# A change to a kernel

A Trainium2 kernel in Tile for eight cores. Each change is traced through the code before it is run; then its result is given, and at the end why.

## The inputs

From the reference program:

~~~python
kernel_name = 'mk_seq_postln_d2_jaxref_r8_15b184'
~~~

The reference program's inputs, by name, type and shape, before any split over the cores:

~~~text
L0_attn_x: bfloat16 [4, 1024, 128]
L0_attn_Wqkv: bfloat16 [384, 128]
L0_attn_Wout: bfloat16 [128, 128]
L0_ffn_Wg: bfloat16 [8, 128]
L0_ffn_W1: bfloat16 [8, 256, 128]
L0_ffn_W2: bfloat16 [8, 256, 128]
L0_ffn_W3: bfloat16 [8, 128, 256]
L1_attn_w_qkv: bfloat16 [384, 128]
L1_attn_w_out: bfloat16 [128, 128]
L1_attn_b_out: bfloat16 [128]
L1_ffn_rW1: bfloat16 [128, 256]
L1_ffn_rb1: bfloat16 [256]
L1_ffn_rW2: bfloat16 [256, 4]
L1_ffn_rb2: bfloat16 [4]
L1_ffn_We1: bfloat16 [4, 128, 512]
L1_ffn_be1: bfloat16 [4, 512]
L1_ffn_We2: bfloat16 [4, 512, 128]
L1_ffn_be2: bfloat16 [4, 128]
~~~

## The kernel

This version passes the check below.

~~~python
import contextlib
import numpy as np
import ml_dtypes
import concourse.bass as bass
from concourse import mybir
BF = mybir.dt.bfloat16
F32 = mybir.dt.float32
U32 = mybir.dt.uint32
AF = mybir.ActivationFunctionType
ALU = mybir.AluOpType
GROUPS = [list(range(8))]
NC_ = 4
W = 128
SCALE = 1.0 / float(np.sqrt(8.0))
EXP_LO = float(np.exp(-10.0))
EXP_HI = float(np.exp(10.0))
EPS = 1e-5
NS = 3
VSTRIDE = 512
def input_shard_spec():
    chip = ("core_a", "core_b", "hbm")
    return {
        "L0_attn_x": (("core_a", "core_b"), None, None),
        "L0_ffn_W1": (chip, None, None),
        "L0_ffn_W2": (chip, None, None),
        "L0_ffn_W3": (chip, None, None),
    }
def _perm():
    src = np.zeros(128, np.int64)
    for g in range(4):
        for i in range(4):
            for d in range(8):
                src[32 * i + 8 * g + d] = (4 * g + i) * 8 + d
    return src
def _const_bf16():
    src = _perm()
    cols = []
    cols.append(np.eye(128, dtype=np.float32))
    pr = np.zeros((128, 128), np.float32)
    ps = np.zeros((128, 128), np.float32)
    for r in range(128):
        pr[src[r], r] = 1.0
        ps[src[r ^ 1], r] = 1.0
    cols += [pr, ps]
    gm = np.zeros((128, 2, 4), np.float32)
    blk = np.zeros((128, 4, 4, 4, 8), np.float32)
    for g in range(4):
        blk[:, g, :, g, :] = 1.0
        for i in range(4):
            gm[32 * i + 8 * g : 32 * i + 8 * g + 8, i % 2, g] = 1.0
    cols += [blk.reshape(128, 512), gm.reshape(128, 8)]
    k = np.arange(128)
    tok = 2 * (k % 64) + k // 64
    u = np.arange(64)
    for p in range(2):
        cols.append((tok[:, None] <= 2 * u[None, :] + p).astype(np.float32))
    return np.concatenate(cols, axis=1).astype(ml_dtypes.bfloat16)
def _rope_tables():
    inv = 1.0 / 10000.0 ** (np.arange(0, 8, 2, dtype=np.float32) / 8)
    rope = np.zeros((2, 128, 2, 2, 512), np.float32)
    for p in range(2):
        for side, par in enumerate((p, 1 - p)):
            t = (2 * np.arange(512) + par).astype(np.float32)
            f = np.outer(t, inv).astype(np.float32)
            for r in range(128):
                d = r % 8
                rope[p, r, 0, side] = np.cos(f[:, d // 2])
                rope[p, r, 1, side] = np.sin(f[:, d // 2]) * (-1.0 if d % 2 == 0 else 1.0)
    return rope
def kernel(tc, ins, outs):
    nc = tc.nc
    out = outs[0]
    x = ins["L0_attn_x"]
    cb_d = nc.inline_tensor(_const_bf16(), name="cbf")
    rope_d = nc.inline_tensor(_rope_tables(), name="crope")
    ENG = mybir.EngineType
    with contextlib.ExitStack() as es:
        es.enter_context(nc.allow_low_precision("bf16 operands"))
        es.enter_context(nc.allow_non_contiguous_dma("weights"))
        cp = es.enter_context(tc.sbuf_pool(name="const", bufs=1))
        wp = es.enter_context(tc.sbuf_pool(name="work", bufs=2))
        pp = es.enter_context(tc.sbuf_pool(name="probs", bufs=8))
        ps_s = es.enter_context(tc.psum_pool(name="ps_s", bufs=2))
        ps_o = es.enter_context(tc.psum_pool(name="ps_o", bufs=1))
        ps_m = es.enter_context(tc.psum_pool(name="ps_m", bufs=3))
        def ct(shape, dt, name):
            return cp.tile(shape, dt, name=name)
        def wt(shape, dt, tag, bufs=None):
            if bufs is None:
                return wp.tile(shape, dt, name=tag, tag=tag)
            return wp.tile(shape, dt, name=tag, tag=tag, bufs=bufs)
        def mt(shape, dt=F32):
            return ps_m.tile(shape, dt, name="m", tag="m")
        xa = ct([128, 4, 2, 128], BF, "xa")
        nc.sync.dma_start(out=xa[:], in_=x[0].rearrange("(j u two) c -> u j two c", two=2, u=128))
        cb = ct([128, cb_d.shape[1]], BF, "cb")
        nc.scalar.dma_start(out=cb[:], in_=cb_d[:, :])
        wq0 = ct([128, 3, 128], BF, "wq0")
        nc.sync.dma_start(out=wq0[:], in_=ins["L0_attn_Wqkv"][:, :].rearrange("(a p) c -> p a c", p=128))
        w12n = ct([128, 2, 2, 128], BF, "w12n")
        w3n = ct([128, 256], BF, "w3n")
        nc.scalar.dma_start(out=w12n[:, 0], in_=ins["L0_ffn_W1"].rearrange("e (p a) c -> p (e a) c", a=2))
        nc.scalar.dma_start(out=w12n[:, 1], in_=ins["L0_ffn_W2"].rearrange("e (p a) c -> p (e a) c", a=2))
        nc.sync.dma_start(out=w3n[:], in_=ins["L0_ffn_W3"].rearrange("e d f -> d (e f)"))
        wo0 = ct([128, 128], BF, "wo0")
        nc.sync.dma_start(out=wo0[:], in_=ins["L0_attn_Wout"][:, :])
        wgn = ct([8, 128], BF, "wgn")
        nc.sync.dma_start(out=wgn[:], in_=ins["L0_ffn_Wg"][:, :])
        wq1 = ct([128, 3, 128], BF, "wq1")
        nc.sync.dma_start(out=wq1[:], in_=ins["L1_attn_w_qkv"][:, :].rearrange("(a p) c -> p a c", p=128))
        wo1 = ct([128, 128], BF, "wo1")
        nc.sync.dma_start(out=wo1[:], in_=ins["L1_attn_w_out"][:, :])
        rope_t = ct([128, 2, 2, 512], F32, "rope")
        par_sp = nc.sync.partition_id() % 2
        nc.sync.dma_start(out=rope_t[:], in_=rope_d[bass.ds(par_sp, 1)].rearrange("o r z s t -> r (o z) s t"))
        bo1 = ct([1, 128], BF, "bo1")
        nc.sync.dma_start(out=bo1[:], in_=ins["L1_attn_b_out"][:].unsqueeze(0))
        rw1 = ct([128, 256], BF, "rw1")
        nc.sync.dma_start(out=rw1[:], in_=ins["L1_ffn_rW1"][:, :])
        rw2 = ct([128, 2, 4], BF, "rw2")
        nc.sync.dma_start(out=rw2[:], in_=ins["L1_ffn_rW2"][:, :].rearrange("(a p) e -> p a e", p=128))
        rb1 = ct([2, 128], BF, "rb1")
        nc.sync.dma_start(out=rb1[:], in_=ins["L1_ffn_rb1"][:].rearrange("(a p) -> a p", p=128))
        rb2 = ct([1, 4], BF, "rb2")
        nc.sync.dma_start(out=rb2[:], in_=ins["L1_ffn_rb2"][:].unsqueeze(0))
        we1 = ct([128, 4, 512], BF, "we1")
        nc.sync.dma_start(out=we1[:], in_=ins["L1_ffn_We1"].rearrange("e d h -> d e h"))
        we2 = ct([128, 4, 4, 128], BF, "we2")
        nc.sync.dma_start(out=we2[:], in_=ins["L1_ffn_We2"].rearrange("e (p a) d -> p e a d", a=4))
        be1 = ct([4, 512], BF, "be1")
        nc.sync.dma_start(out=be1[:], in_=ins["L1_ffn_be1"][:, :])
        be2 = ct([1, 4, 128], BF, "be2")
        nc.sync.dma_start(out=be2[:], in_=ins["L1_ffn_be2"][:, :].unsqueeze(0))
        va0 = ct([128, 8 * VSTRIDE + 32], BF, "va0")
        va1 = ct([128, 8 * VSTRIDE + 32], BF, "va1")
        nc.vector.memset(va0[:].bitcast(U32), 0)
        ident = cb[:, 0:128]
        permr = cb[:, 128:256]
        perms = cb[:, 256:384]
        ones_g = cb[:, 384:896].rearrange("p (g m) -> p g m", g=4)
        pid_v = nc.vector.partition_id()
        par_v = pid_v % 2
        gm = ct([128, 8], F32, "gm")
        nc.vector.tensor_copy(gm[:], cb[:, 896:904])
        mask = ct([128, 64], BF, "mask")
        nc.vector.tensor_copy(mask[:], cb[:, 904:1032].rearrange("p (t u) -> p t u", t=2)[:, bass.ds(par_v, 1), :].rearrange("p o u -> p (o u)"))
        gmb = ct([128, 8, W], BF, "gmb")
        nc.gpsimd.tensor_copy(gmb[:], cb[:, 896:904].unsqueeze(2).broadcast_to([128, 8, W]))
        ebase = ct([128, 8], F32, "ebase")
        nc.gpsimd.memset(ebase[:], float(np.e))
        identf = ct([128, 128], F32, "identf")
        nc.gpsimd.tensor_copy(identf[:], ident)
        ones1 = ct([1, 128], BF, "ones1")
        nc.gpsimd.memset(ones1[:], 1.0)
        ones1f = ct([1, 128], F32, "ones1f")
        nc.gpsimd.memset(ones1f[:], 1.0)
        mhalf = ct([128, 2], F32, "mhalf")
        nc.gpsimd.memset(mhalf[:], -0.5)
        iota = ct([128, 8], F32, "iota")
        for e in range(8):
            nc.gpsimd.memset(iota[:, e : e + 1], float(e))
        def v_block(va, kb):
            f = va[:, VSTRIDE * kb : VSTRIDE * kb + 544].rearrange("p (g r) -> p g r", r=136)
            return f[:, :, 0:128].rearrange("p g (i h) -> p g i h", h=32)[:, :, :, 0:8]
        def va_of(va, kb, g):
            return va[:, VSTRIDE * kb + 128 * g : VSTRIDE * kb + 128 * g + 128]
        es.enter_context(tc.manual_schedule(engines={ENG.PE, ENG.Activation}))
        xT = ct([128, 8, 2, 64], BF, "xT")
        for j2 in range(2):
            t = mt([128, 2, 2, 2, 64], BF)
            for j in range(2):
                for two in range(2):
                    nc.tensor.transpose(t[:, j, :, two, :], xa[:, 2 * j2 + j, two, :], ident)
            dst = xT[:, 4 * j2 : 4 * j2 + 4].rearrange("p k t u -> p (k t u)")
            s = t[:].rearrange("p j h t u -> p (j h t u)")
            if j2 == 0:
                nc.vector.tensor_copy(dst, s)
            else:
                nc.scalar.copy(dst, s)
        wT0 = ct([128, 3, 128], BF, "wT0")
        t = mt([128, 3, 128], BF)
        for a in range(3):
            nc.tensor.transpose(t[:, a, :], wq0[:, a, :], permr)
        nc.vector.tensor_copy(wT0[:], t[:])
        xoT = ct([128, 512], BF, "xoT")
        nc.vector.tensor_copy(
            xoT[:].rearrange("p (k u) -> p k u", u=64),
            xT[:, :, bass.ds(par_v, 1), :].rearrange("p k o u -> p k (o u)"),
        )
        kT0 = [ct([128, 512], BF, f"kT0_{h}") for h in range(2)]
        qm0 = [ct([128, 8, 128], BF, f"qm0_{c}") for c in range(4)]
        def k_proj(h, eng):
            t = mt([128, 512])
            nc.tensor.matmul(t[:], lhsT=wT0[:, 1, :], rhs=xT[:, 4 * h : 4 * h + 4].rearrange("p k t u -> p (k t u)"), start=True, stop=True)
            if eng == "a":
                nc.scalar.copy(kT0[h][:], t[:])
            else:
                nc.vector.tensor_copy(kT0[h][:], t[:])
        def q_mask(c):
            nc.vector.tensor_tensor(
                qm0[c][:], q0s[:, 128 * c : 128 * c + 128].unsqueeze(1).broadcast_to([128, 8, W]),
                cb[:, 896:904].unsqueeze(2).broadcast_to([128, 8, W]), ALU.mult,
            )
        def v_proj(k4):
            t = mt([128, 4, 128])
            for k in range(4):
                kb = 4 * k4 + k
                nc.tensor.matmul(t[:, k, :], lhsT=xT[:, kb].rearrange("p t u -> p (t u)"), rhs=wT0[:, 2, :], start=True, stop=True)
            for k in range(4):
                nc.vector.tensor_copy(v_block(va0, 4 * k4 + k), t[:, k, :].rearrange("p (i g d) -> p g i d", i=4, g=4))
        def q_mask_pool(c):
            for k in range(0, 8, 2):
                nc.gpsimd.tensor_tensor(
                    qm0[c][:, k : k + 2], q0s[:, 128 * c : 128 * c + 128].unsqueeze(1).broadcast_to([128, 2, W]),
                    gmb[:, k : k + 2], ALU.mult,
                )
                yield
        k_proj(0, "a")
        qps = mt([128, 512])
        nc.tensor.matmul(qps[:], lhsT=wT0[:, 0, :], rhs=xoT[:], start=True, stop=True)
        q0s = ct([128, 512], BF, "q0s")
        nc.vector.tensor_copy(q0s[:], qps[:])
        q_mask(0)
        for c in range(1, 4):
            for _ in q_mask_pool(c):
                pass
        wmine = ct([128, 6, 128], BF, "wmine")
        t = mt([128, 6, 128], BF)
        for z in range(2):
            for a in range(2):
                nc.tensor.transpose(t[:, 2 * z + a, :], w12n[:, z, a, :], ident)
        for a in range(2):
            nc.tensor.transpose(t[:, 4 + a, :], w3n[:].rearrange("d (p a) -> d a p", a=2)[:, a, :], ident)
        nc.scalar.copy(wmine[:], t[:])
        wall = ct([128, 8, 6, 128], BF, "wall")
        with tc.collective(replica_groups=GROUPS, shared_outs=[wall[:]], sems=1) as cc:
            (recv,) = cc.sems
            inc = cc.remote_dma_broadcast_einops(wall[:], wmine[:], remote_sem=recv, repeat="R p z f -> S p R z f")
            cc.wait_inc(recv, inc, acquire=[wall[:]])
        v_proj(0)
        def startup_rest():
            yield
            k_proj(1, "v")
            yield
            v_proj(1)
            yield
        Wt = {}
        def wbuild():
            wo0p = ct([128, 128], BF, "wo0p")
            nc.gpsimd.tensor_copy(
                wo0p[:].rearrange("p (i g d) -> p i g d", i=4, g=4),
                wo0[:].rearrange("p (g i d) -> p i g d", i=4, g=4),
            )
            Wt["woT0"] = ct([128, 128], BF, "woT0")
            t = mt([128, 136], BF)
            nc.tensor.transpose(t[:, 0:128], wo0p[:], ident)
            nc.tensor.transpose(t[:, 128:136], wgn[:], ident[0:8, 0:8])
            nc.vector.tensor_copy(Wt["woT0"][:], t[:, 0:128])
            Wt["wgT"] = ct([128, 8], F32, "wgT")
            nc.vector.tensor_copy(Wt["wgT"][:], t[:, 128:136])
            yield
        def wbuild1():
            for k in range(4):
                n = (8 * VSTRIDE + 32) // 4
                nc.gpsimd.memset(va1[:, n * k : n * k + n].bitcast(U32), 0)
            wo1p = ct([128, 128], BF, "wo1p")
            nc.gpsimd.tensor_copy(
                wo1p[:].rearrange("p (i g d) -> p i g d", i=4, g=4),
                wo1[:].rearrange("p (g i d) -> p i g d", i=4, g=4),
            )
            Wt["wT1"] = ct([128, 5, 128], BF, "wT1")
            t = mt([128, 6, 128], BF)
            for n, (a, pm) in enumerate(((0, permr), (0, perms), (1, permr), (1, perms), (2, permr))):
                nc.tensor.transpose(t[:, n, :], wq1[:, a, :], pm)
            nc.tensor.transpose(t[:, 5, :], wo1p[:], ident)
            nc.scalar.copy(Wt["wT1"][:], t[:, 0:5, :])
            Wt["woT1"] = ct([128, 128], BF, "woT1")
            nc.vector.tensor_copy(Wt["woT1"][:], t[:, 5, :])
            yield
        def wconv():
            Wt["rw1f"] = ct([128, 256], F32, "rw1f")
            nc.gpsimd.tensor_copy(Wt["rw1f"][:], rw1[:])
            Wt["rw2f"] = ct([128, 2, 4], F32, "rw2f")
            nc.gpsimd.tensor_copy(Wt["rw2f"][:], rw2[:])
            yield
        def wbuild2():
            t = mt([128, 24], BF)
            nc.tensor.transpose(t[:, 0:2], rb1[:], ident[0:2, 0:2])
            for a in range(4):
                nc.tensor.transpose(t[:, 4 + 4 * a : 8 + 4 * a], be1[:].rearrange("e (p a) -> e a p", a=4)[:, a, :], ident[0:4, 0:4])
            Wt["rb1f"] = ct([128, 2], F32, "rb1f")
            nc.vector.tensor_copy(Wt["rb1f"][:], t[:, 0:2])
            Wt["be1T"] = ct([128, 16], F32, "be1T")
            nc.vector.tensor_copy(Wt["be1T"][:].rearrange("p (e a) -> p a e", a=4), t[:, 4:20].rearrange("p (a e) -> p a e", a=4))
            Wt["rb2f"] = ct([1, 4], F32, "rb2f")
            nc.gpsimd.tensor_copy(Wt["rb2f"][:], rb2[:])
            yield
        def layernorm(r, dst):
            st = wt([128, 6], F32, "lnst")
            mv = wt([128, 2], F32, "lnmv")
            nc.vector.bn_stats(st[:], r[:])
            nc.vector.bn_aggr(mv[:], st[:])
            ve = wt([128, 1], F32, "lnve")
            nc.vector.tensor_scalar(ve[:], mv[:, 1:2], EPS, None, ALU.add)
            rs = wt([128, 1], F32, "lnrs")
            nc.gpsimd.tensor_tensor(rs[:], ve[:], mhalf[:, 0:1], ALU.pow)
            nc.vector.tensor_scalar(dst if isinstance(dst, bass.AP) else dst[:], r[:], mv[:, 0:1], rs[:], ALU.subtract, ALU.mult)
        def normalized(o):
            rc = wt([128, W], F32, "rc")
            nc.vector.reciprocal(rc[:], o[:, 1, :])
            on = wt([128, W], BF, "on", bufs=3)
            nc.vector.tensor_tensor(on[:], o[:, 0, :], rc[:], ALU.mult)
            return on
        def wout(on, wo, bias, res):
            y = mt([128, 128])
            nc.tensor.matmul(y[:], lhsT=on[:], rhs=wo[:], start=True, stop=(bias is None))
            if bias is not None:
                nc.tensor.matmul(y[:], lhsT=ones1[:], rhs=bias, start=False, stop=True)
            r = wt([128, 128], F32, "r")
            nc.vector.tensor_tensor(r[:], y[:], res, ALU.add)
            return r
        def top2(sc):
            m8 = wt([128, 8], F32, "m8")
            ix = wt([128, 8], U32, "ix")
            nc.vector.max(m8[:], sc[:])
            nc.vector.max_index(ix[:], m8[:], sc[:])
            ixf = wt([128, 2], F32, "ixf")
            nc.vector.tensor_copy(ixf[:], ix[:, 0:2])
            oh = wt([128, 2, 8], F32, "oh")
            for k in range(2):
                nc.vector.tensor_scalar(oh[:, k, :], iota[:], ixf[:, k : k + 1], None, ALU.is_equal)
            return m8, oh
        x2s = [ct([128, 128], F32, f"x2_{c}") for c in range(4)]
        x2B = [ct([128, 2, W], BF, f"x2B_{c}") for c in range(4)]
        kT1 = [ct([128, 2, W], BF, f"kT1_{c}") for c in range(4)]
        qm1 = [ct([128, 8, W], BF, f"qm1_{c}") for c in range(4)]
        oacc = [ct([128, 2, W], F32, f"oacc{c}") for c in range(4)]
        ready = set()
        ffn_busy = [False]
        def wait(n):
            for _ in range(n):
                yield
        def on_act(c, k):
            return c < 2
        def chain0(c, on):
            yield
            yield
            xo = xa[:, c, bass.ds(par_v, 1), :].rearrange("p o c -> p (o c)")
            r = wout(on, Wt["woT0"], None, xo)
            x1 = wt([128, 128], F32, "x1")
            layernorm(r, x1)
            yield from wait(3 if c == 3 else 4)
            xt = mt([128, 128])
            nc.tensor.transpose(xt[:], x1[:], identf[:])
            x1Tf = wt([128, W], F32, "xTf")
            nc.vector.tensor_copy(x1Tf[:], xt[:])
            x1T = wt([128, W], BF, "xTb")
            nc.gpsimd.tensor_copy(x1T[:], x1Tf[:])
            yield from wait(2)
            while ffn_busy[0]:
                yield
            ffn_busy[0] = True
            hs, hids = {}, {}
            ept, lag = (2, 4) if c == 3 else (1, 3)
            gt = None
            ys = []
            yg = wt([128, 8, 128], BF, "yg")
            acc = x1
            for e in range(8 + lag + lag % ept):
                if e < 8:
                    h = mt([128, 2, 2, W])
                    for z in range(2):
                        for a in range(2):
                            nc.tensor.matmul(h[:, z, a, :], lhsT=wall[:, e, 2 * z + a, :], rhs=x1T[:], start=True, stop=True)
                    hs[e] = h
                if e == 0:
                    rt = mt([128, 8])
                    nc.tensor.matmul(rt[:], lhsT=x1Tf[:], rhs=Wt["wgT"][:], start=True, stop=True)
                    sc = wt([128, 8], F32, "sc")
                    nc.vector.tensor_copy(sc[:], rt[:])
                    m8, oh = top2(sc)
                    df = wt([128, 1], F32, "df")
                    nc.vector.tensor_tensor(df[:], m8[:, 1:2], m8[:, 0:1], ALU.subtract)
                if lag <= e < 8 + lag:
                    y = mt([128, 128])
                    for a in range(2):
                        nc.tensor.matmul(y[:], lhsT=hids[e - lag][:, a, :], rhs=wall[:, e - lag, 4 + a, :], start=(a == 0), stop=(a == 1))
                    ys.append((y, e - lag))
                if e < 8:
                    h = hs[e]
                    th = wt([128, 2, W], F32, "th")
                    nc.scalar.activation(th[:], h[:, 0], AF.Tanh, scale=0.5)
                    u = wt([128, 2, W], F32, "u")
                    nc.vector.scalar_tensor_tensor(u[:], th[:], 1.0, h[:, 0], ALU.add, ALU.mult)
                    hid = wt([128, 2, W], BF, "hid", bufs=8)
                    nc.vector.tensor_tensor(hid[:], u[:], h[:, 1], ALU.mult)
                    hids[e] = hid
                while ys:
                    y, k = ys.pop(0)
                    if on_act(c, k):
                        nc.scalar.activation(yg[:, k, :], y[:], AF.Copy, scale=gt[:, k : k + 1])
                    else:
                        nacc = wt([128, 128], F32, "acc", bufs=4)
                        nc.vector.scalar_tensor_tensor(nacc[:], y[:], gt[:, k : k + 1], acc[:], ALU.mult, ALU.add)
                        acc = nacc
                if e % ept == ept - 1:
                    yield
                if e == 7:
                    ffn_busy[0] = False
                if e == ept - 1:
                    ee = wt([128, 1], F32, "ee")
                    nc.scalar.activation(ee[:], df[:], AF.Exp)
                    den = wt([128, 1], F32, "den")
                    nc.vector.tensor_scalar(den[:], ee[:], 1.0, 2.0, ALU.add, ALU.mult)
                    p1 = wt([128, 1], F32, "p1")
                    nc.vector.reciprocal(p1[:], den[:])
                    p2 = wt([128, 1], F32, "p2")
                    nc.vector.tensor_tensor(p2[:], p1[:], ee[:], ALU.mult)
                    gt = wt([128, 8], F32, "gt")
                    nc.vector.tensor_scalar(gt[:], oh[:, 0, :], p1[:], None, ALU.mult)
                    nc.vector.scalar_tensor_tensor(gt[:], oh[:, 1, :], p2[:], gt[:], ALU.mult, ALU.add)
            ks = [k for k in range(8) if on_act(c, k)]
            if ks:
                y = mt([128, 128])
                for k in ks:
                    nc.tensor.matmul(y[:], lhsT=ident, rhs=yg[:, k, :], start=(k == ks[0]), stop=(k == ks[-1]))
                nacc = wt([128, 128], F32, "acc", bufs=4)
                nc.vector.tensor_tensor(nacc[:], y[:], acc[:], ALU.add)
                acc = nacc
            x2 = x2s[c]
            layernorm(acc, x2)
            yield from wait(3 if c == 3 else 4)
            xt = mt([128, 128])
            nc.tensor.transpose(xt[:], x2[:], identf[:])
            nc.vector.tensor_copy(x2B[c][:, 0, :], xt[:])
            ev = wt([128, 8, W], BF, "ev", bufs=4)
            with tc.collective(replica_groups=GROUPS, shared_outs=[ev[:]], sems=1) as cc:
                (recv,) = cc.sems
                inc = cc.remote_dma_broadcast_einops(ev[:], x2B[c][:, 0, :], remote_sem=recv, repeat="R p f -> S p R f")
                cc.wait_inc(recv, inc, acquire=[ev[:]])
            evv = ev[:].rearrange("p (b two) f -> p b two f", two=2)
            nc.vector.tensor_copy(x2B[c][:, 1, :], evv[:, bass.ds(pid_v // 2, 1), bass.ds(1 - par_v, 1), :].rearrange("p b o f -> p (b o f)"))
            yield from wait(2)
            t = mt([128, 2, W])
            for z in range(2):
                nc.tensor.matmul(t[:, z, :], lhsT=Wt["wT1"][:, z, :], rhs=x2B[c][:, 0, :], start=True, stop=True)
            ra = wt([128, 2, W], F32, "raq")
            nc.vector.tensor_tensor(ra[:], t[:], rope_t[:, :, 0, 128 * c : 128 * c + 128], ALU.mult)
            rq = wt([128, W], BF, "rq")
            nc.gpsimd.tensor_tensor(rq[:], ra[:, 0, :], ra[:, 1, :], ALU.add)
            for k in range(0, 8, 2):
                nc.gpsimd.tensor_tensor(qm1[c][:, k : k + 2], rq[:].unsqueeze(1).broadcast_to([128, 2, W]), gmb[:, k : k + 2], ALU.mult)
                yield
            yield
            t = mt([128, 2, 2, W])
            for z in range(2):
                nc.tensor.matmul(t[:, z], lhsT=Wt["wT1"][:, 2 + z, :], rhs=x2B[c][:], start=True, stop=True)
            ra = wt([128, 2, 2, W], F32, "rak", bufs=1)
            nc.vector.tensor_tensor(ra[:], t[:], rope_t[:, :, :, 128 * c : 128 * c + 128], ALU.mult)
            nc.gpsimd.tensor_tensor(kT1[c][:], ra[:, 0], ra[:, 1], ALU.add)
            t = mt([128, 2, 128])
            for s in range(2):
                nc.tensor.matmul(t[:, s, :], lhsT=x2B[c][:, s, :], rhs=Wt["wT1"][:, 4, :], start=True, stop=True)
            for s in range(2):
                nc.vector.tensor_copy(v_block(va1, 2 * c + s), t[:, s, :].rearrange("p (i g d) -> p g i d", i=4, g=4))
            yield
            yield
            ready.add(c)
        staged = []
        def chain1(c, on):
            last = c == 3
            yield from wait(3)
            r = wout(on, Wt["woT1"], bo1[:], x2s[c][:])
            x3 = wt([128, 128], F32, "x3", bufs=4)
            layernorm(r, x3)
            yield from wait(4)
            xt = mt([128, 128])
            nc.tensor.transpose(xt[:], x3[:], identf[:])
            x3T = wt([128, W], BF, "xTb")
            nc.vector.tensor_copy(x3T[:], xt[:])
            x3Tf = wt([128, W], F32, "xTf")
            nc.vector.tensor_copy(x3Tf[:], xt[:])
            yield from wait(2)
            t = mt([128, 2, W])
            for a in range(2):
                nc.tensor.matmul(t[:, a, :], lhsT=Wt["rw1f"][:, 128 * a : 128 * a + 128], rhs=x3Tf[:], start=True, stop=True)
            if last:
                rh = wt([128, 2, W], F32, "rh", bufs=4)
                hid = wt([128, 16, W], BF, "hidb", bufs=4)
                for a in range(2):
                    nc.scalar.activation(rh[:, a, :], t[:, a, :], AF.Gelu, bias=Wt["rb1f"][:, a : a + 1])
                staged.append((x3, rh, hid))
                for e in range(4):
                    h = mt([128, 4, W])
                    for a in range(4):
                        nc.tensor.matmul(h[:, a, :], lhsT=we1[:, e, :].rearrange("d (p a) -> d a p", a=4)[:, a, :], rhs=x3T[:], start=True, stop=True)
                    for a in range(4):
                        k = 4 * e + a
                        nc.scalar.activation(hid[:, k, :], h[:, a, :], AF.Gelu, bias=Wt["be1T"][:, k : k + 1])
                    yield
                return
            rp = wt([128, 2, W], F32, "rp", bufs=3)
            nc.vector.tensor_tensor(rp[:], t[:], Wt["rb1f"][:].unsqueeze(2).broadcast_to([128, 2, W]), ALU.add)
            hp = wt([128, 16, W], F32, "hp", bufs=3)
            for e in range(4):
                yield
                h = mt([128, 4, W])
                for a in range(4):
                    nc.tensor.matmul(h[:, a, :], lhsT=we1[:, e, :].rearrange("d (p a) -> d a p", a=4)[:, a, :], rhs=x3T[:], start=True, stop=True)
                nc.vector.tensor_tensor(hp[:, 4 * e : 4 * e + 4, :], h[:], Wt["be1T"][:, 4 * e : 4 * e + 4].unsqueeze(2).broadcast_to([128, 4, W]), ALU.add)
            yield
            staged.append((x3, rp, hp))
        def gelu(src, tag, dt):
            dst = wt(list(src.shape), dt, tag, bufs=4)
            nc.scalar.activation(dst[:], src[:], AF.Gelu)
            return dst
        def router1(rh):
            lg = mt([128, 4])
            for a in range(2):
                nc.tensor.matmul(lg[:], lhsT=rh[:, a, :], rhs=Wt["rw2f"][:, a, :], start=(a == 0), stop=False)
            nc.tensor.matmul(lg[:], lhsT=ones1f[:], rhs=Wt["rb2f"][:], start=False, stop=True)
            sc = wt([128, 8], F32, "scb", bufs=4)
            nc.gpsimd.memset(sc[:, 4:8], -1e30)
            nc.vector.tensor_copy(sc[:, 0:4], lg[:])
            m8, oh = top2(sc)
            dl = wt([128, 4], F32, "dl")
            nc.vector.tensor_scalar(dl[:], sc[:, 0:4], m8[:, 0:1], None, ALU.subtract)
            pe = wt([128, 4], F32, "pe")
            nc.gpsimd.tensor_tensor(pe[:], ebase[:, 0:4], dl[:], ALU.pow)
            cw = wt([128, 4], F32, "cw", bufs=4)
            nc.vector.tensor_tensor(cw[:], oh[:, 0, 0:4], oh[:, 1, 0:4], ALU.add)
            sm = wt([128, 1], F32, "sm")
            nc.vector.tensor_reduce(sm[:], pe[:], mybir.AxisListType.X, ALU.add)
            rs = wt([128, 1], F32, "rs")
            nc.vector.reciprocal(rs[:], sm[:])
            nc.vector.scalar_tensor_tensor(cw[:], pe[:], rs[:], cw[:], ALU.mult, ALU.mult)
            return cw
        def down1(c, x3, hid, cw):
            acc = x3
            for e in range(4):
                y = mt([128, 128])
                for a in range(4):
                    nc.tensor.matmul(y[:], lhsT=hid[:, 4 * e + a, :], rhs=we2[:, e, a, :], start=(a == 0), stop=False)
                nc.tensor.matmul(y[:], lhsT=ones1[:], rhs=be2[:, e, :], start=False, stop=True)
                nacc = wt([128, 128], F32, "acc", bufs=4)
                nc.vector.scalar_tensor_tensor(nacc[:], y[:], cw[:, e : e + 1], acc[:], ALU.mult, ALU.add)
                acc = nacc
            yo = ct([128, 128], BF, f"yo{c}")
            layernorm(acc, yo)
            return yo
        def send_out(cs, yos):
            evs = [wt([128, 8, 128], BF, "ev", bufs=4) for _ in cs]
            with tc.collective(replica_groups=GROUPS, shared_outs=[ev[:] for ev in evs], sems=1) as cc:
                (recv,) = cc.sems
                inc = 0
                for ev, yo in zip(evs, yos):
                    inc += cc.remote_dma_broadcast_einops(ev[:], yo[:], remote_sem=recv, repeat="R p f -> S p R f")
                cc.wait_inc(recv, inc, acquire=[ev[:] for ev in evs])
            ov = out.rearrange("b (j u two) c -> j u b (two c)", u=128, two=2)
            for c, ev in zip(cs, evs):
                nc.sync.dma_start(out=ov[c], in_=ev[:].rearrange("p (b two) c -> p b (two c)", two=2))
        class Job:
            def __init__(self, layer, c, units, done, need=()):
                self.layer, self.c, self.units, self.done, self.need = layer, c, units, done, need
                self.o = None
                self.left = len(units)
                self.started = set()
        def emit_s(job, unit, ip):
            kb, off, w = unit
            n = 4 * w
            s = ps_s.tile([128, 2, 512], F32, name="s", tag="s")
            for b in range(2):
                r = slice(64 * b, 64 * b + 64)
                if job.layer == 0:
                    k = kT0[kb // 4][r, 128 * (kb % 4) : 128 * (kb % 4) + 128]
                    q = qm0[job.c]
                else:
                    k = kT1[kb // 2][r, kb % 2, :]
                    q = qm1[job.c]
                nc.tensor.matmul(
                    s[:, b, 0:n], lhsT=k, rhs=q[r, 4 * ip : 4 * ip + 4, off : off + w],
                    start=True, stop=True, tile_position=(64 * b, 0),
                )
            p = pp.tile([128, 2, 512], BF, name="p", tag="p")
            nc.scalar.activation(p[:, :, 0:n], s[:, :, 0:n], AF.Exp, scale=SCALE)
            if job.layer == 0:
                nc.vector.tensor_scalar(p[:, :, 0:n], p[:, :, 0:n], EXP_LO, EXP_HI, ALU.max, ALU.min)
                if kb >= 2 * job.c:
                    pv = p[:, :, 0:n].rearrange("p b (g w) -> p b g w", g=4)[:, :, :, 0:64]
                    nc.vector.tensor_tensor(pv, pv, mask[:].unsqueeze(1).unsqueeze(1).broadcast_to([128, 2, 4, 64]), ALU.mult)
            return p
        def emit_pv(job, unit, ps):
            kb, off, w = unit
            if job.o is None:
                job.o = ps_o.tile([128, 2, W], F32, name="o", tag="o")
            job.left -= 1
            last = job.left == 0
            va = va0 if job.layer == 0 else va1
            for g in range(4):
                for z in range(2):
                    lhs = va_of(va, kb, g) if z == 0 else ones_g[:, g, :]
                    for i in range(4):
                        st = i not in job.started
                        job.started.add(i)
                        nc.tensor.matmul(
                            job.o[32 * i : 32 * i + 32, z, off : off + w],
                            lhsT=lhs[:, 32 * i : 32 * i + 32],
                            rhs=ps[i % 2][:, i // 2, g * w : g * w + w],
                            start=st, stop=last, tile_position=(0, 32 * i),
                            skip_group_check=True,
                        )
            if last:
                job.done(job)
        sides = []
        queue = []
        def start_side(gen):
            queue.append(gen)
        def tick():
            while len(sides) < NS and queue:
                sides.append(queue.pop(0))
            for g in list(sides):
                try:
                    next(g)
                except StopIteration:
                    sides.remove(g)
        def done0(job):
            start_side(chain0(job.c, normalized(job.o)))
            if job.c == 0:
                start_side(wbuild1())
            if job.c == 3:
                start_side(wconv())
                start_side(wbuild2())
        def done1(first, final):
            def f(job):
                c = job.c
                if final and first:
                    start_side(chain1(c, normalized(job.o)))
                elif first:
                    nc.vector.tensor_copy(oacc[c][:], job.o[:])
                else:
                    nc.vector.tensor_tensor(oacc[c][:], job.o[:], oacc[c][:], ALU.add)
                    if final:
                        start_side(chain1(c, normalized(oacc[c])))
            return f
        jobs = []
        for c in range(4):
            units = []
            for kb in [2 * c, 2 * c + 1] + list(range(2 * c)):
                off = max(0, 64 * kb - 128 * c)
                units.append((kb, off, W - off))
            jobs.append(Job(0, c, units, done0))
        def job1(q, kcs, first, final):
            units = [(2 * kc + s, 0, W) for kc in kcs for s in range(2)]
            jobs.append(Job(1, q, units, done1(first, final), need=tuple(set(kcs) | {q})))
        job1(0, [0], True, False)
        job1(1, [0, 1], True, False)
        job1(0, [1], False, False)
        job1(0, [2], False, False)
        job1(2, [0, 1, 2], True, False)
        job1(1, [2], False, False)
        job1(0, [3], False, True)
        job1(1, [3], False, True)
        job1(2, [3], False, True)
        job1(3, [0, 1, 2, 3], True, True)
        sides.append(startup_rest())
        sides.append(wbuild())
        pend = []
        def flush():
            while pend:
                emit_pv(*pend.pop(0))
        for job in jobs:
            while not set(job.need) <= ready:
                flush()
                tick()
            for unit in job.units:
                ps = [emit_s(job, unit, 0)]
                tick()
                ps.append(emit_s(job, unit, 1))
                if len(pend) >= 2:
                    emit_pv(*pend.pop(0))
                pend.append((job, unit, ps))
                tick()
        flush()
        while len(staged) < 3:
            tick()
        (last_chain,) = list(queue) + list(sides)
        def step(g, n):
            for _ in range(n):
                next(g, None)
        rhs = [gelu(staged[c][1], "rh", F32) for c in range(3)]
        hids = [gelu(staged[c][2], "hidb", BF) for c in range(3)]
        step(last_chain, 4)
        cws = [router1(rhs[0]), router1(rhs[1])]
        step(last_chain, 4)
        cws.append(router1(rhs[2]))
        step(last_chain, 6)
        x33, rh3, hid3 = staged[3]
        yo = [down1(0, staged[0][0], hids[0], cws[0])]
        cws.append(router1(rh3))
        yo.append(down1(1, staged[1][0], hids[1], cws[1]))
        send_out((0, 1), yo)
        yo3 = down1(3, x33, hid3, cws[3])
        yo2 = down1(2, staged[2][0], hids[2], cws[2])
        send_out((3, 2), [yo3, yo2])
~~~

## The check

Each version is built for the chip and then run in the instruction-level simulator with its race detector on. The run must end, and the outputs must be finite and agree with the reference within bounds. A version can fail by a data race, a semaphore race, a deadlock, NaN or inf, wrong values, a read of memory that it has not written, or a refusal by the build. The simulator fills memory that was never written with NaN and refuses most reads of bytes that still belong to an earlier tile. Tile gives a tile its slot at its first write; tiles of one tag take their slots in the order in which the code first writes them, while other ready work may be reordered; a deadlock over slots is found when the kernel is built.

## Change 1, to the kernel above

~~~diff
--- before.py
+++ after.py
@@ -15,6 +15,7 @@
 EXP_LO = float(np.exp(-10.0))
 EXP_HI = float(np.exp(10.0))
 EPS = 1e-5
+S_SAFE = 60.0
 NS = 3
 VSTRIDE = 512
 def input_shard_spec():
@@ -55,6 +56,12 @@
     for p in range(2):
         cols.append((tok[:, None] <= 2 * u[None, :] + p).astype(np.float32))
     return np.concatenate(cols, axis=1).astype(ml_dtypes.bfloat16)
+def _sums_bf16():
+    cols = []
+    r = np.arange(128)
+    cols.append((r[:, None] // 8 == r[None, :] // 8).astype(np.float32))
+    cols.append(np.ones((128, 128), np.float32))
+    return np.concatenate(cols, axis=1).astype(ml_dtypes.bfloat16)
 def _rope_tables():
     inv = 1.0 / 10000.0 ** (np.arange(0, 8, 2, dtype=np.float32) / 8)
     rope = np.zeros((2, 128, 2, 2, 512), np.float32)
@@ -71,9 +78,11 @@
     nc = tc.nc
     out = outs[0]
     x = ins["L0_attn_x"]
+    cb2_d = nc.inline_tensor(_sums_bf16(), name="cbs")
     cb_d = nc.inline_tensor(_const_bf16(), name="cbf")
     rope_d = nc.inline_tensor(_rope_tables(), name="crope")
     ENG = mybir.EngineType
+    FL_ENG = [ENG.PE, ENG.Activation, ENG.DVE]
     with contextlib.ExitStack() as es:
         es.enter_context(nc.allow_low_precision("bf16 operands"))
         es.enter_context(nc.allow_non_contiguous_dma("weights"))
@@ -113,6 +122,8 @@
         rope_t = ct([128, 2, 2, 512], F32, "rope")
         par_sp = nc.sync.partition_id() % 2
         nc.sync.dma_start(out=rope_t[:], in_=rope_d[bass.ds(par_sp, 1)].rearrange("o r z s t -> r (o z) s t"))
+        cb2 = ct([128, 256], BF, "cb2")
+        nc.sync.dma_start(out=cb2[:], in_=cb2_d[:, :])
         bo1 = ct([1, 128], BF, "bo1")
         nc.sync.dma_start(out=bo1[:], in_=ins["L1_attn_b_out"][:].unsqueeze(0))
         rw1 = ct([128, 256], BF, "rw1")
@@ -137,6 +148,7 @@
         ident = cb[:, 0:128]
         permr = cb[:, 128:256]
         perms = cb[:, 256:384]
+        hsum, ones_all = cb2[:, 0:128], cb2[:, 128:256]
         ones_g = cb[:, 384:896].rearrange("p (g m) -> p g m", g=4)
         pid_v = nc.vector.partition_id()
         par_v = pid_v % 2
@@ -305,11 +317,46 @@
             rs = wt([128, 1], F32, "lnrs")
             nc.gpsimd.tensor_tensor(rs[:], ve[:], mhalf[:, 0:1], ALU.pow)
             nc.vector.tensor_scalar(dst if isinstance(dst, bass.AP) else dst[:], r[:], mv[:, 0:1], rs[:], ALU.subtract, ALU.mult)
+        def exact_attention():
+            s = ps_s.tile([128, 2, 512], F32, name="s", tag="s")
+            t = mt([128, 8, 128], BF)
+            ob = wt([128, 128], BF, "ob", bufs=1)
+            p = wt([128, 2, 512], BF, "pslow", bufs=1)
+            pt = wt([128, 8, 128], BF, "ptslow", bufs=1)
+            st = wt([128, 4], F32, "stslow", bufs=1)
+            mxr, nm, sm, rc = (st[:, n : n + 1] for n in range(4))
+            for c in range(4):
+                for i in range(4):
+                    b, ip = i // 2, i % 2
+                    r = slice(64 * b, 64 * b + 64)
+                    for g in range(4):
+                        for kc in range(4):
+                            nc.tensor.matmul(
+                                s[:, kc // 2, 256 * (kc % 2) : 256 * (kc % 2) + 256],
+                                lhsT=qm1[c][r, 4 * ip + g, :], rhs=kT1[kc][r].rearrange("p s w -> p (s w)"),
+                                start=True, stop=True, tile_position=(64 * b, 0),
+                            )
+                        nc.vector.tensor_reduce(mxr, s[:].rearrange("p a n -> p (a n)"), mybir.AxisListType.X, ALU.max)
+                        nc.vector.tensor_scalar(nm, mxr, -SCALE, None, ALU.mult)
+                        nc.scalar.activation(p[:], s[:], AF.Exp, bias=nm, scale=SCALE, accum_out=sm)
+                        for kb in range(8):
+                            nc.tensor.transpose(t[:, kb, :], p[:, kb // 4, 128 * (kb % 4) : 128 * (kb % 4) + 128], ident)
+                        nc.vector.tensor_copy(pt[:], t[:])
+                        col = 32 * i + 8 * g
+                        for kb in range(8):
+                            nc.tensor.matmul(s[:, 0, 0:8], lhsT=pt[:, kb, :], rhs=va_of(va1, kb, g)[:, col : col + 8], start=(kb == 0), stop=(kb == 7))
+                        nc.vector.reciprocal(rc, sm)
+                        nc.vector.tensor_scalar(ob[:, col : col + 8], s[:, 0, 0:8], rc, None, ALU.mult)
+                nc.tensor.transpose(t[:, 0, :], ob[:], ident)
+                nc.vector.tensor_copy(oslow[:, c, :], t[:, 0, :])
         def normalized(o):
             rc = wt([128, W], F32, "rc")
             nc.vector.reciprocal(rc[:], o[:, 1, :])
             on = wt([128, W], BF, "on", bufs=3)
             nc.vector.tensor_tensor(on[:], o[:, 0, :], rc[:], ALU.mult)
+            return on
+        def chosen(c, on):
+            nc.vector.copy_predicated(on[:], flag[:].broadcast_to([128, W]), oslow[:, c, :])
             return on
         def wout(on, wo, bias, res):
             y = mt([128, 128])
@@ -335,7 +382,12 @@
         kT1 = [ct([128, 2, W], BF, f"kT1_{c}") for c in range(4)]
         qm1 = [ct([128, 8, W], BF, f"qm1_{c}") for c in range(4)]
         oacc = [ct([128, 2, W], F32, f"oacc{c}") for c in range(4)]
+        nb = ct([128, 3, 4], F32, "nb")
+        oslow = ct([128, 4, W], BF, "oslow")
+        nc.gpsimd.memset(oslow[:].bitcast(U32), 0)
+        flag = ct([128, 1], U32, "flag")
         ready = set()
+        bounded = []
         ffn_busy = [False]
         def wait(n):
             for _ in range(n):
@@ -465,7 +517,27 @@
                 nc.vector.tensor_copy(v_block(va1, 2 * c + s), t[:, s, :].rearrange("p (i g d) -> p g i d", i=4, g=4))
             yield
             yield
+            sq = wt([128, 3, W], BF, "sq")
+            nc.gpsimd.tensor_tensor(sq[:, 0], rq[:], rq[:], ALU.mult)
+            nc.gpsimd.tensor_tensor(sq[:, 1:3], kT1[c][:], kT1[c][:], ALU.mult)
             ready.add(c)
+            yield from wait(2)
+            t = mt([128, 3, W])
+            nc.tensor.matmul(t[:], lhsT=hsum, rhs=sq[:], start=True, stop=True)
+            nc.vector.tensor_reduce(nb[:, :, c], t[:], mybir.AxisListType.X, ALU.max)
+            if c == 3:
+                mx = wt([128, 2], F32, "mx")
+                nc.vector.tensor_reduce(mx[:, 0:1], nb[:, 0, :], mybir.AxisListType.X, ALU.max)
+                nc.vector.tensor_reduce(mx[:, 1:2], nb[:, 1:3, :].rearrange("p a c -> p (a c)"), mybir.AxisListType.X, ALU.max)
+                un = wt([128, 1], F32, "un")
+                nc.vector.tensor_tensor(un[:], mx[:, 0:1], mx[:, 1:2], ALU.mult)
+                ok = wt([128, 1], BF, "ok")
+                nc.vector.tensor_scalar(ok[:], un[:], 8.0 * S_SAFE * S_SAFE, None, ALU.is_le)
+                yield
+                t = mt([128, 1])
+                nc.tensor.matmul(t[:], lhsT=ones_all, rhs=ok[:], start=True, stop=True)
+                nc.vector.tensor_scalar(flag[:], t[:], 127.5, None, ALU.is_lt)
+                bounded.append(c)
         staged = []
         def chain1(c, on):
             last = c == 3
@@ -634,13 +706,13 @@
             def f(job):
                 c = job.c
                 if final and first:
-                    start_side(chain1(c, normalized(job.o)))
+                    start_side(chain1(c, chosen(c, normalized(job.o))))
                 elif first:
                     nc.vector.tensor_copy(oacc[c][:], job.o[:])
                 else:
                     nc.vector.tensor_tensor(oacc[c][:], job.o[:], oacc[c][:], ALU.add)
                     if final:
-                        start_side(chain1(c, normalized(oacc[c])))
+                        start_side(chain1(c, chosen(c, normalized(oacc[c]))))
             return f
         jobs = []
         for c in range(4):
@@ -668,7 +740,13 @@
         def flush():
             while pend:
                 emit_pv(*pend.pop(0))
+        checked = False
         for job in jobs:
+            if job.layer == 1 and bounded and not checked:
+                checked = True
+                fl = nc.values_load(flag[0:1, 0:1], engines=FL_ENG, min_val=0, max_val=1)
+                with tc.If(fl != 0):
+                    exact_attention()
             while not set(job.need) <= ready:
                 flush()
                 tick()
~~~

### Trace

1. Hunks, in order.
- `S_SAFE = 60.0`: a constant.
- `_sums_bf16`: [128, 256] bf16, a block-of-8 sum matrix and all ones.
- `cb2_d`, `FL_ENG`: a DRAM constant and an engine list (PE, Activation, DVE).
- `cb2` tile and its DMA; the views `hsum`, `ones_all`.
- `exact_attention`: one `s` tile (tag "s"), one `m` tile, work tags "ob", "pslow", "ptslow", "stslow" with bufs=1.
- `chosen`: `copy_predicated` of `oslow` into `on` under `flag`.
- `nb`, `oslow` (memset to 0), `flag`, `bounded`.
- tail of `chain0`: `sq`, norm matmul, `nb[:, :, c]`; for c == 3 also `mx`, `un`, `ok`, `flag`.
- `done1`: two calls wrapped in `chosen`.
- job loop: one `values_load` and `tc.If`.

2. SBUF space, per partition. Const tiles of the passing code add up to about 99,472 B, work to 84,224 B (largest: hp 24,576, hidb 16,384, ev 8,192) and probs to 16,384 B, in all 200,080 B. The change adds cb2 512, oslow 1,024, nb 64, flag 32, ob 256, pslow 2,048, ptslow 2,048, stslow 32, sq 2 x 768 = 1,536, mx/un/ok 192: 7,744 B. The total is 207,824 B. The Trainium skill's SBUF page gives 224 - 16, about 208 KiB, usable. About 5,000 B remain, so it fits.

3. PSUM. Tag "s" holds 2 x 2 banks, "o" 1, "m" 3: eight already. The new `m` tiles are [128,8,128] bf16 = 2,048 B, [128,3,128] fp32 = 1,536 B and [128,1]. Each fits one bank; the N = 384 matmul stays within 512 columns.

4. Is `flag` written before its reads? In `chain0(3)`, `ready.add(c)` is followed by `yield from wait(2)`, whose first yield ends that tick. Tick 1 reaches the second yield. Tick 2 emits the norm matmul, `ok` and the inner `yield`. Tick 3 writes `flag` and runs `bounded.append(c)`. So `bounded` lags `ready` by three ticks.

5. Worst case for that lag: `job1(0, [3], False, True)` tests `bounded` before its `while`, finds it empty, flushes and ticks until 3 is ready. Its two units then tick twice each, four ticks, and `pend` becomes [u0, u1] with no PV emitted because `len(pend) >= 2` is false both times. The next job, `job1(1, [3], ...)`, finds `bounded` set after tick 3 of 4 and emits the load and the If. The PV of u1, hence `done1` and `chosen(0)`, comes only in that job's second unit. If 3 becomes ready earlier, the If comes no later than this. So `flag` and `oslow` both precede `chosen` in program order.

6. Do `qm1`, `kT1`, `va1` exist for all four c at the If? `bounded` is set only by chain 3, after its own writes. Jobs already passed required 0, 1 and 2 in `ready`. All the blocks read in `exact_attention` are written.

7. Not-taken path: `chosen` reads `oslow` in every run. `nc.gpsimd.memset(oslow[:].bitcast(U32), 0)` covers 1,024 B = 256 words, so the read finds written bytes. `on` was fully written by `normalized` before.

8. Head mapping if taken. `gm` sets rows 32i+8g to column (i % 2, g); the code takes `b, ip = i // 2, i % 2`, index `4 * ip + g`, rows 64b..64b+63: one head. For i=0,g=0: rows 0-63, index 0. For i=3,g=3: rows 64-127, index 7. Key column is 256·kc + 128·s + w, so block kb = 2kc+s, the block written by `v_block(va1, 2 * c + s)`. `va_of(va1, kb, g)[:, col:col+8]` starts at 512kb+128g+32i+8g = 512kb+136g+32i, exactly `v_block`'s address. `ob` gets 16 x 8 = 128 columns, transposed to [feature, query], the layout of `on`.

9. PSUM hazards there. Two QK matmuls with start=True share a bank over disjoint columns. The second clears bits, not data, and neither accumulates. The PV chain into `s[:, 0, 0:8]` starts with start at kb == 0. Could row tiles (0,0) and (64,0) collide in bank 0 when i goes from 1 to 2? Between them come the reduce, the Exp, the transposes and the PV reads on other engines, each a data dependency on `s` or `t`, so the writes are ordered. Tile's tracker also orders accesses of a bank by two different engines within one tile.

10. Engine legality. GpSimd gets only SBUF operands: `sq` from `rq` and `kT1`, the memset. Inside the If only PE, ACT and DVE are used, matching `FL_ENG`. VectorE has one PSUM input in each new op. All partition starts are 0. `flag` is written by DVE as U32 from a PSUM compare. Whether the builder takes a U32 predicate with bf16 data, or `values_load` and `tc.If` under `manual_schedule`, is not decided by the printed lines.

11. Slots and deadlock. Is any `m` or `s` tile alive across the If? `chain0(3)` has ended, no `chain1` has started, wconv and wbuild2 hold none over a yield, and `pend` holds only `p` tiles (at most 4 of 8). So the new `s` and `m` can obtain slots. `rq` now lives until `sq`, about 7 ticks longer, with 2 slots. Chain c+2's `rq` comes later: FFN turns take 8 ticks each through `ffn_busy`, so chain 1's `sq` lies near its FFN start + 24 and chain 3's `rq` at about + 27 or later.

12. Values. `hsum` sums squares over r // 8, one head. `un` is max q² x max k²; the limit 8·60² bounds the scaled score by 60. `nb[:, :, c]` is filled for each c before the c == 3 reduction. `ok` sums to 128 through `ones_all`, and 128 < 127.5 is false, so `flag` = 0; otherwise the branch computes the same attention with a max subtracted. With `flag` = 0 the main path is finite, and the branch's own values are finite too; nothing else in the main path changed value.

13. End of the program: `(last_chain,)` needs one generator. `chain0(3)` ends by tick 3, before any `chain1` starts at tick 4 or later, so the sides are populated as before and only `chain1(3)` is left. The steps of 4 + 4 + 6 cover its 13 yields.

14. Weighing. No printed line gives a fault. The riskiest access is the read of `flag` and `oslow` in `chosen`; the two-unit lag of `pend` against the three-tick lag of `bounded`, with the memset, closes it. The remaining doubt is the builder's treatment of the If and of the predicate dtype. The forecast is a pass.

Verdict before the run: it passes the check (chance of passing: 77 in 100).

### Result

The version passed the check.

## Why change 1 passed

A near version deadlocked:

~~~text
concourse.bass_interp.DeadlockException: Deadlock detected!
Tile p_2792 (needed by I-2781, BassTileConditionalBlock from kernel.py::752) is waiting for a slot of tag 'p' (without tag= or offset=, a tile's tag is its name) of pool 'probs' (bufs=8); only 4 of that tag's slots are held (by p_2688, p_2693, p_2730, p_2735), but this control-flow block can't start until as many are free as its body uses.
If the tiles on a line above must be live at the same time, raise bufs= for their tag or give some of them another tag.
Core 0, ins I-5039, InstMatmult from kernel.py::656 deadlocked waiting for instruction I-5001, InstMatmult from kernel.py::329 to start in instruction I-5039
[cut]
~~~

From that version to this one:

~~~diff
--- before.py
+++ after.py
@@ -319,11 +319,16 @@
             nc.vector.tensor_scalar(dst if isinstance(dst, bass.AP) else dst[:], r[:], mv[:, 0:1], rs[:], ALU.subtract, ALU.mult)
         def exact_attention():
+            s = ps_s.tile([128, 2, 512], F32, name="s", tag="s")
+            t = mt([128, 8, 128], BF)
+            ob = wt([128, 128], BF, "ob", bufs=1)
+            p = wt([128, 2, 512], BF, "pslow", bufs=1)
+            pt = wt([128, 8, 128], BF, "ptslow", bufs=1)
+            st = wt([128, 4], F32, "stslow", bufs=1)
+            mxr, nm, sm, rc = (st[:, n : n + 1] for n in range(4))
             for c in range(4):
-                ob = wt([128, 128], BF, "ob")
                 for i in range(4):
                     b, ip = i // 2, i % 2
                     r = slice(64 * b, 64 * b + 64)
                     for g in range(4):
-                        s = ps_s.tile([128, 2, 512], F32, name="s", tag="s")
                         for kc in range(4):
                             nc.tensor.matmul(
@@ -332,26 +337,17 @@
                                 start=True, stop=True, tile_position=(64 * b, 0),
                             )
-                        mxr = wt([128, 1], F32, "mxr")
-                        nc.vector.tensor_reduce(mxr[:], s[:].rearrange("p a n -> p (a n)"), mybir.AxisListType.X, ALU.max)
-                        nm = wt([128, 1], F32, "nm")
-                        nc.vector.tensor_scalar(nm[:], mxr[:], -SCALE, None, ALU.mult)
-                        p = pp.tile([128, 2, 512], BF, name="p", tag="p")
-                        sm = wt([128, 1], F32, "smr")
-                        nc.scalar.activation(p[:], s[:], AF.Exp, bias=nm[:], scale=SCALE, accum_out=sm[:])
-                        t = mt([128, 8, 128], BF)
+                        nc.vector.tensor_reduce(mxr, s[:].rearrange("p a n -> p (a n)"), mybir.AxisListType.X, ALU.max)
+                        nc.vector.tensor_scalar(nm, mxr, -SCALE, None, ALU.mult)
+                        nc.scalar.activation(p[:], s[:], AF.Exp, bias=nm, scale=SCALE, accum_out=sm)
                         for kb in range(8):
                             nc.tensor.transpose(t[:, kb, :], p[:, kb // 4, 128 * (kb % 4) : 128 * (kb % 4) + 128], ident)
-                        pt = pp.tile([128, 8, 128], BF, name="p", tag="p")
                         nc.vector.tensor_copy(pt[:], t[:])
-                        o = mt([128, 8])
                         col = 32 * i + 8 * g
                         for kb in range(8):
-                            nc.tensor.matmul(o[:], lhsT=pt[:, kb, :], rhs=va_of(va1, kb, g)[:, col : col + 8], start=(kb == 0), stop=(kb == 7))
-                        rc = wt([128, 1], F32, "rcs")
-                        nc.vector.reciprocal(rc[:], sm[:])
-                        nc.vector.tensor_scalar(ob[:, col : col + 8], o[:], rc[:], None, ALU.mult)
-                t = mt([128, 128], BF)
-                nc.tensor.transpose(t[:], ob[:], ident)
-                nc.vector.tensor_copy(oslow[:, c, :], t[:])
+                            nc.tensor.matmul(s[:, 0, 0:8], lhsT=pt[:, kb, :], rhs=va_of(va1, kb, g)[:, col : col + 8], start=(kb == 0), stop=(kb == 7))
+                        nc.vector.reciprocal(rc, sm)
+                        nc.vector.tensor_scalar(ob[:, col : col + 8], s[:, 0, 0:8], rc, None, ALU.mult)
+                nc.tensor.transpose(t[:, 0, :], ob[:], ident)
+                nc.vector.tensor_copy(oslow[:, c, :], t[:, 0, :])
         def normalized(o):
             rc = wt([128, W], F32, "rc")
~~~

The easiest place to break was the slots held when `tc.If(fl != 0)` is reached. `pend` can then hold two units, each with two `p` tiles: four of the eight "probs" slots. They are freed only by `emit_pv`, which the code issues after the block.

The rule comes from the message: the block "can't start until as many are free as its body uses". The near version allocated both `p` and `pt` in the inner loop as `pp.tile(..., name="p", tag="p")`, two in each of 64 inner passes (16 heads for each of four query blocks). Four slots were free and the block still waited, so its body counted on more than four. The message says "only 4 of that tag's slots are held (by p_2688, p_2693, p_2730, p_2735)". Outside the block only `emit_s` writes that tag, and only tiles in `pend` still have readers behind the block, at most four of them, so these are the tiles in `pend`. The block waited for slots that only later matmuls release, and those stand behind the block. The last line of the message shows the order on the tensor engine, not a release: counted from the diffs, line 656 of the near version is the matmul in `emit_s`, which frees no `p` tile, and it waits for the block's own score matmul at line 329 to start.

Here `p = wt([128, 2, 512], BF, "pslow", bufs=1)` and `pt = wt([128, 8, 128], BF, "ptslow", bufs=1)` give the body its own slots, written nowhere else. The body takes one `s` slot of two and one `m` slot of three. No chain holds an `m` tile over the block, and `emit_s` has finished each `s` with its Exp. The block can start without any later PV.

On a chip. No chip run of this version is shown, and a pass in the simulator leaves that open.

The trace in hindsight. Step 11 came nearest: it counted "at most 4 of 8" `p` tiles and free `s` and `m` slots. It did not state that a block needs all its slots before it starts, nor name "pslow" and "ptslow" as what keeps the body off tag "p". Step 14 put the main risk elsewhere.

Step 11, "about 7 ticks longer", is false: `rq` was last read at k = 6, four yields before `sq`; seven is the distance from its creation. The same step's "8 ticks each" holds for chains 0 to 2 only: chain 3, with `ept` = 2, holds `ffn_busy` for four ticks, which leaves the step's conclusion as it was.

Step 10, "All partition starts are 0", is false: for b = 1, `r` starts at 64. "one PSUM input in each new op" is false too: `nm` has none.

The pass settles the builder's treatment of the U32 predicate, `values_load` and the If. No print shows whether the branch was taken.

To carry over. When a conditional block is added to a Tile kernel, count for each pool tag the slots its body uses against those still held by tiles whose last readers are issued after the block; give the body its own tags where the two meet.
